# A change to a kernel

A Trainium2 kernel in raw Bass. Each change is traced through the code before it is run; then its result is given, and at the end why.

## The inputs

The reference program's inputs, by name, type and shape:

~~~text
x: float32 [128, 128, 128]
adj: float32 [128, 128, 128]
L0_gnn_Wq: float32 [128, 128]
L0_gnn_bq: float32 [128]
L0_gnn_Wk: float32 [128, 128]
L0_gnn_bk: float32 [128]
L0_gnn_Wv: float32 [128, 128]
L0_gnn_bv: float32 [128]
L0_gnn_Wo: float32 [128, 128]
L0_gnn_bo: float32 [128]
L0_ffn_Wr: float32 [128, 8]
L0_ffn_W1s: float32 [128, 512]
L0_ffn_b1s: float32 [512]
L0_ffn_W2s: float32 [512, 128]
L0_ffn_b2s: float32 [128]
L0_ffn_W1p: float32 [8, 128, 512]
L0_ffn_b1p: float32 [8, 512]
L0_ffn_W2p: float32 [8, 512, 128]
L0_ffn_b2p: float32 [8, 128]
~~~

## The kernel

This version passes the check below. Parts that the changes do not touch are left out, as marked.

~~~python
from contextlib import ExitStack
import concourse.bass as bass
from concourse import mybir
ALU = mybir.AluOpType
ACT = mybir.ActivationFunctionType
AX_X = mybir.AxisListType.X
F32 = mybir.dt.float32
U32 = mybir.dt.uint32
I32 = mybir.dt.int32
F16 = mybir.dt.float16
BF16 = mybir.dt.bfloat16
P = 128
NT = 128
GT = 4
NG = NT // GT
H = 8
HD = 16
VW = HD + 1
NEG = -9000000000000000.0
EPS = 1e-5
E = 8
EA = E + 1
FC = 4
F = FC * P
TOP = 2
SHARED = E
UT = GT * P
NU = TOP * NT * P // UT + E
ROW = P + 2
XS = 64.0
WS = 64.0
HS = 16.0
PS = 1024.0
VS = 16.0
def attention_phase(nc, ctx, d, x_res, x_rows, logits, xT_dram, slots_dram):
    def sb(name, shape, dt=F32):
        return ctx.enter_context(nc.sbuf_tensor(name, shape, dt))
    def ps(name, shape, dt=F32):
        return ctx.enter_context(nc.psum_tensor(name, shape, dt))
    def sem(name):
        return ctx.enter_context(nc.semaphore(name))
# ... lines 42 to 61 left out
    QT = sb("QT", [P, 2, GT * P])
    KT = sb("KT", [P, 2, 2, GT * P])
    V = sb("V", [P, 2, 2, GT, H, VW], F16)
# ... lines 65 to 72 left out
    x16 = sb("x16", [P, GT, 2, P], F16)
# ... lines 74 to 87 left out
    S = ps("S", [P, 4, 512])
    PT = ps("PT", [P, 2, H, P], F16)
    PV = ps("PV", [P, 512])
# ... lines 91 to 97 left out
    loaded = [sem("loaded0"), sem("loaded1")]
# ... lines 99 to 103 left out
    def wait(eng, name, count):
        if not (isinstance(count, int) and count <= 0):
            eng.wait_ge(s[name], count)
    def set_up(eng, g):
        if not isinstance(g, int):
            eng.wait_ge(prep, 4)
    def has(g, off=0, n=NG):
        return not isinstance(g, int) or 0 <= g - off < n
# ... lines 112 to 128 left out
    NCONST = 12
    nc_block = ctx.enter_context(nc.Block())
    @nc_block.sync
    def _(sp):
        for dst, src in ((ident[:], d["ident"]), (parity[:], d["parity"]), (wq[:], d["Wq"]), (wk[:], d["Wk"]),
                         (wv[:], d["Wv"]), (wo[:], d["Wo"]), (wr[:], d["Wr"]),
                         (cols[:, 0:1], d["bq"].unsqueeze(1)), (cols[:, 1:2], d["bk"].unsqueeze(1)),
                         (cols[:, 2:3], d["bv"].unsqueeze(1)),
                         (bo_rows[:], d["bo"].unsqueeze(0).to_broadcast([P, P])),
                         (no_pair[:], d["no_pair"])):
            sp.dma_start(dst, src).then_inc(consts, 16)
        def load(g, q):
            wait(sp, "mask_ready", g - 1)
            sp.dma_start(x_res[:, bass.ds(g * GT, GT), :],
                         d["x"][bass.ds(g * GT, GT)].rearrange("b t c -> t b c")).then_inc(loaded[q], 16)
            sp.dma_start(adj[:, q], d["adj"][bass.ds(g * GT, GT)].rearrange("b t c -> t b c")).then_inc(loaded[q], 16)
        def store_xT(g, q):
            wait(sp, "x2T_sb", g + 1)
            sp.dma_start(xT_dram[bass.ds(g, 1)].rearrange("o p a t -> p o a t"),
                         xT[:, q].unsqueeze(1)).then_inc(xT_stored[q], 16)
        def blank_slots(unit, n):
            sp.dma_start(slots_dram[bass.ds(unit * UT, n * UT), :].rearrange("(j p) c -> p j c", p=P),
                         blank[:].unsqueeze(1).to_broadcast([P, n * GT, ROW])).then_inc(slots_blank, 16)
        load(0, 0)
        load(1, 1)
        load(2, 0)
        load(3, 1)
        loops = NG // 2 - 2
        per_loop = NU // loops
        sp.wait_ge(blank_ready, 2)
        blank_slots(loops * per_loop, NU - loops * per_loop)
        with sp.Fori(2, NG // 2) as r:
            load(2 * r, 0)
            load(2 * r + 1, 1)
            store_xT(2 * r - 4, 0)
            store_xT(2 * r - 3, 1)
            blank_slots((r - 2) * per_loop, per_loop)
        for g in range(NG - 4, NG):
            store_xT(g, g % 2)
        sp.wait_ge(slots_blank, 16 * (loops + 1))
        sp.wait_ge(xT_stored[0], 16 * NG // 2)
        sp.wait_ge(xT_stored[1], 16 * NG // 2)
    def pair_blocks(eng, step):
        step(-1, 1)
        step(0, 0)
        step(1, 1)
        with eng.Fori(1, NG // 2 - 1) as r:
            step(2 * r, 0)
            step(2 * r + 1, 1)
        step(NG - 2, 0)
        step(NG - 1, 1)
        step(NG, 0)
        step(NG + 1, 1)
    @nc_block.gpsimd
    def _(pool):
        pool.wait_ge(consts, 16 * NCONST)
        pool.memset(ones[:], 1.0).then_inc(prep, 1)
        pool.memset(V[:, :, 1, :, :, HD:VW], 0.0)
        pool.memset(V[:, :, 0, :, :, HD:VW], VS).then_inc(prep, 1)
        pool.memset(half[:], -0.5)
        pool.memset(blank[:, 0:P], 0)
        pool.memset(blank[:, P + 1:ROW], 0).then_inc(blank_ready, 1)
        pool.tensor_copy(blank[:, P:P + 1], no_pair[:]).then_inc(blank_ready, 1)
        pool.tensor_copy(ident16[:], ident[:]).then_inc(prep, 1)
        pool.tensor_copy(identb[:], ident[:]).then_inc(prep, 1)
        def norm1(g, q):
            wait(pool, "ln1_stats", g + 1)
            wait(pool, "xT_ps", g)
            pool.tensor_tensor(rs1[:, q], ve1[:, q], half[:], ALU.pow).then_inc(s["rs1_done"], 1)
            xg = x_res[:, bass.ds(g * GT, GT), :]
            pool.wait_ge(s["rs1_done"], 1)
            pool.tensor_tensor(xc[:], xg, mv1[:, q, :, 0:1].to_broadcast([P, GT, P]),
                               ALU.subtract).then_inc(s["xc1_done"], 1)
            wait(pool, "rs1_done", g + 1)
            wait(pool, "xc1_done", g + 1)
            pool.tensor_tensor(xn[:], xc[:], rs1[:, q].unsqueeze(2).to_broadcast([P, GT, P]),
                               ALU.mult).then_inc(s["xn_ready"], 1)
            set_up(pool, g)
            wait(pool, "xn_ready", g + 1)
            if isinstance(g, int) and g == 0:
                pool.wait_ge(prep, 11)
            pool.tensor_tensor(xg, xg, out_bias[:].unsqueeze(1).to_broadcast([P, GT, P]),
                               ALU.add).then_inc(s["bias_added"], 1)
        def split(g):
            wait(pool, "ln2_stats", g + 1)
            wait(pool, "rows_kept", g)
            pool.tensor_tensor(rs2s[:], ve2[:], half[:], ALU.pow).then_inc(s["rs2_done"], 1)
            pool.tensor_tensor(xc2[:], x_res[:, bass.ds(g * GT, GT), :], mv2[:, :, 0:1].to_broadcast([P, GT, P]),
                               ALU.subtract).then_inc(s["xc2_done"], 1)
            wait(pool, "rs2_done", g + 1)
            wait(pool, "xc2_done", g + 1)
            pool.tensor_tensor(xs2[:], xc2[:], rs2s[:].unsqueeze(2).to_broadcast([P, GT, P]),
                               ALU.mult).then_inc(s["xs2_done"], 1)
            set_up(pool, g)
            wait(pool, "x2T_ps", g)
            wait(pool, "xs2_done", g + 1)
            pool.tensor_copy(x16[:, :, 0], xs2[:]).then_inc(s["hi_done"], 1)
            wait(pool, "hi_done", g + 1)
            pool.tensor_tensor(x16[:, :, 1], xs2[:], x16[:, :, 0], ALU.subtract).then_inc(s["split_done"], 1)
            set_up(pool, g)
            wait(pool, "split_done", g + 1)
            pool.tensor_copy(x_rows[:, bass.ds(g * GT, GT), :], x16[:].rearrange("p j a c -> p j (a c)"))\
                .then_inc(s["rows_kept"], 1)
        def step(g, q):
            if isinstance(g, int) and g == -1:
                norm1(0, 0)
            if has(g, 2):
                split(g - 2)
            if has(g, -2):
                norm1(g + 2, q)
        pair_blocks(pool, step)
    @nc_block.vector
    def _(dve):
        dve.wait_ge(consts, 16 * NCONST)
        dve.wait_ge(prep, 4)
        dve.tensor_scalar(wr64[:], wr[:], WS, None, ALU.mult).then_inc(prep, 1)
        dve.tensor_scalar(bv_mat[:], ones[:], cols[:, 2:3], None, ALU.mult).then_inc(prep, 1)
        dve.tensor_scalar(qb[:], cols[:, 0:1], 0.25, None, ALU.mult).then_inc(prep, 1)
        dve.tensor_scalar(kb[:], parity[:], cols[:, 1:2], None, ALU.mult).then_inc(prep, 1)
        dve.wait_ge(prep, 8)
        dve.tensor_copy(wr16[:, 0], wr64[:]).then_inc(prep, 1)
        dve.wait_ge(prep, 9)
        dve.tensor_tensor(wr16[:, 1], wr64[:], wr16[:, 0], ALU.subtract).then_inc(prep, 1)
        dve.wait_ge(bias_ps, 1)
        dve.tensor_tensor(out_bias[:], M0[:, 0:P], bo_rows[:], ALU.add).then_inc(prep, 1)
        def stats1(g, q):
            set_up(dve, g)
            dve.wait_ge(loaded[q], (g // 2 + 1) * 32 if isinstance(g, int) else (g - q) * 16 + 32)
            wait(dve, "xn_ready", g - 1)
            wait(dve, "aggr1", g)
            for j in range(GT):
                last = dve.bn_stats(bn1[:, j, :], x_res[:, g * GT + j, :])
            last.then_inc(s["bn1_done"], 1)
            wait(dve, "bn1_done", g + 1)
            if not isinstance(g, int):
                dve.memset(turn[:], 0.0)
            for j in range(GT):
                last = dve.bn_aggr(mv1[:, q, j, :], bn1[:, j, :])
            last.then_inc(s["aggr1"], 1)
            wait(dve, "aggr1", g + 1)
            dve.tensor_scalar(ve1[:, q], mv1[:, q, :, 1], EPS, None, ALU.add).then_inc(s["ln1_stats"], 1)
        def mask(g, q):
            dve.wait_ge(loaded[q], (g // 2 + 1) * 32 if isinstance(g, int) else (g - q) * 16 + 32)
            wait(dve, "s_ps", (g - 1) * GT if isinstance(g, int) else g * GT - GT)
            dve.tensor_scalar(negmask[:, q], adj[:, q], 0.0, NEG, ALU.is_le, ALU.mult).then_inc(s["mask_ready"], 1)
        def residual_and_stats2(g):
            wait(dve, "out_ps", g + 1)
            wait(dve, "bias_added", g + 1)
            xg = x_res[:, bass.ds(g * GT, GT), :]
            dve.tensor_tensor(xg, M0[:, :].rearrange("p (j c) -> p j c", j=GT), xg, ALU.add).then_inc(s["x2_done"], 1)
            set_up(dve, g)
            wait(dve, "x2_done", g + 1)
# ... lines 281 to 290 left out
            wait(dve, "aggr2", g + 1)
            dve.tensor_scalar(ve2[:], mv2[:, :, 1], EPS, 1.0 / (XS * XS), ALU.add, ALU.mult).then_inc(s["ln2_stats"], 1)
        def normalise(t, j):
            wait(dve, "pv_ps", t + 1)
# ... lines 295 to 297 left out
            if j == 0:
                wait(dve, "aT_ps", t // GT if isinstance(t, int) else t * 0 + t_group(t))
            dve.tensor_tensor(attn[:, j], PVh[:, :, 0:HD], rden[:].unsqueeze(2).to_broadcast([P, H, HD]),
                              ALU.mult).then_inc(s["norm_done"], 1)
        group_now = [0]
        def t_group(t):
            return group_now[0]
# ... lines 305 to 313 left out
        def low_probs(t, b):
            wait(dve, "p_hi", t + 1)
            dve.scalar_tensor_tensor(out=p16[:, b, 1], in0=probs[:, b], scalar=PS, in1=p16[:, b, 0],
                                     op0=ALU.mult, op1=ALU.subtract).then_inc(s["p_lo"], 1)
        def keep_low_transposed(t):
            wait(dve, "pt_ps", t + 1)
            wait(dve, "pv_ps", t)
            dve.tensor_copy(pT16[:, 1], PT[:, 1]).then_inc(s["pt_lo_sb"], 1)
        def low_values(g, q):
            wait(dve, "v_hi", g + 1)
            dve.scalar_tensor_tensor(out=V[:, q, 1, :, :, 0:HD].rearrange("p j h c -> p (j h) c"),
                                     in0=M0[:, :].rearrange("p (j c) -> p j c", c=HD), scalar=VS,
                                     in1=V[:, q, 0, :, :, 0:HD].rearrange("p j h c -> p (j h) c"),
                                     op0=ALU.mult, op1=ALU.subtract).then_inc(s["v_sb"], 1)
        def step(g, q):
            if isinstance(g, int) and g == -1:
# ... lines 330 to 355 left out
    def _(act):
        act.wait_ge(prep, 8)
        def evac(task, g, q):
            if task == "xT":
                wait(act, "xT_ps", g + 1)
                act.activation(xnT[:], M0[:, :], ACT.Copy).then_inc(s["xT_sb"], 1)
            elif task == "Q":
                wait(act, "q_ps", g + 1)
                act.activation(QT[:, q], M0[:, :], ACT.Identity, bias=qb[:], scale=0.25).then_inc(s["q_sb"], 1)
            elif task == "K":
                wait(act, "k_ps", g + 1)
                act.activation(KT[:, q, 0], M0[:, :], ACT.Identity, bias=kb[:, 0:1], scale=parity[:, 0:1])
                act.activation(KT[:, q, 1], M0[:, :], ACT.Identity, bias=kb[:, 1:2],
                               scale=parity[:, 1:2]).then_inc(s["k_sb"], 1)
            elif task == "V":
                wait(act, "v_ps", g + 1)
                act.activation(V[:, q, 0, :, :, 0:HD].rearrange("p j h c -> p (j h) c"),
                               M0[:, :].rearrange("p (j c) -> p j c", c=HD), ACT.Copy, scale=VS).then_inc(s["v_hi"], 1)
            elif task == "aT":
                wait(act, "aT_ps", g + 1)
                act.activation(attnT[:], M0[:, :], ACT.Copy).then_inc(s["aT_sb"], 1)
            elif task == "x2T":
                wait(act, "x2T_ps", g + 1)
                if not isinstance(g, int) or g >= 2:
                    act.wait_ge(xT_stored[q], g * 8 if q == 0 else (g - 1) * 8)
                act.activation(xT[:, q], M16, ACT.Copy).then_inc(s["x2T_sb"], 1)
            elif task == "lg":
                set_up(act, g)
                wait(act, "lg_ps", g + 1)
                act.activation(logits[:, bass.ds(g * GT, GT), :], M0[:, 0:GT * E].rearrange("p (j e) -> p j e", e=E),
                               ACT.Copy, scale=1.0 / (XS * WS)).then_inc(s["lg_sb"], 1)
        def slot_tasks(g, q, j):
            a, b = {0: (("xT", g + 1, 1 - q), ("Q", g + 1, 1 - q)), 1: (("K", g + 1, 1 - q), ("V", g + 1, 1 - q)),
                    2: (("x2T", g - 2, q), ("aT", g - 1, 1 - q)), 3: (("lg", g - 2, q), None)}[j]
            return a, b
        def step(g, q):
            for j in range(GT):
                t = g * GT + j
                a = slot_tasks(g, q, j)[0]
                b = slot_tasks(g, q, j - 1)[1] if j else None
                if has(t, 1, NT):
                    wait(act, "sub_done", t)
                    pr = probs[:, (j - 1) % 2]
                    act.activation(pr, pr, ACT.Exp).then_inc(s["exp_done"], 1)
                    wait(act, "exp_done", t)
                    wait(act, "pt_ps", t - 2)
                    act.activation(p16[:, (j - 1) % 2, 0], pr, ACT.Copy, scale=PS).then_inc(s["p_hi"], 1)
                if b and has(b[1]):
                    evac(*b)
                if has(a[1]):
                    evac(*a)
                if has(t, 1, NT):
                    wait(act, "pt_ps", t)
                    wait(act, "pv_ps", t - 1)
                    act.activation(pT16[:, 0], PT[:, 0], ACT.Copy).then_inc(s["pt_hi_sb"], 1)
        pair_blocks(act, step)
    @nc_block.tensor
    def _(pe):
# ... lines 414 to 459 left out
        def step(g, q):
            for j in range(GT):
# ... lines 462 to 464 left out
                if has(t, 0, NT):
# ... lines 466 to 469 left out
                    for r in range(4):
                        rows = slice(32 * r, 32 * r + 32)
                        pe.matmul(S_heads[:, r], QT[rows, q, j * P:(j + 1) * P], KT[rows, q, :, j * P:(j + 1) * P],
                                  start=True, stop=False)
                    for r in range(4):
# ... lines 475 to 489 left out
                    m0_task(*tasks[0], g)
                if has(t, 1, NT):
                    wait(pe, "p_lo", t)
                    wait(pe, "pt_hi_sb", t - 1)
                    wait(pe, "pt_lo_sb", t - 1)
                    for part in range(2):
                        for h in range(H):
                            mm = pe.transpose(PT[:, part, h], p16[:, (j - 1) % 2, part, h], ident16[:])
                    mm.then_inc(s["pt_ps"], 1)
                if has(tasks[1][1]):
                    m0_task(*tasks[1], g)
        pair_blocks(pe, step)
def router_phase(nc, ctx, d, f, logits, mask, pair_weight, pair_slot, unit_expert):
    def sb(name, shape, dt=F32):
        return ctx.enter_context(nc.sbuf_tensor(name, shape, dt))
    def sem(name):
        return ctx.enter_context(nc.semaphore(name))
    rank_key = sb("rank_key", [P, E])
    before = sb("before", [P, P])
    all_ones = sb("all_ones", [P, P])
    unit_ids = sb("unit_ids", [1, NU])
    pick1 = sb("pick1", [P, NT, E])
    pick2 = sb("pick2", [P, NT, E])
    rest = sb("rest", [P, NT, E])
    eq = sb("eq", [P, NT, E])
    run_a = rest
    run_b = logits
    m1, m2, key, diff, e2, den, slot_f = (sb(f"rt_{n}", [P, NT]) for n in "abcdefg")
    need = sb("need", [P, E])
# ... lines 519 to 526 left out
    w_scaled, w_hi, w_split = sem("w_scaled"), sem("w_hi"), sem("w_split")
    loaded, diff_ready, exp2_ready = sem("rt_loaded"), sem("diff_ready"), sem("exp2_ready")
    routed, counts_ready, totals_ready = sem("routed"), sem("counts_ready"), sem("totals_ready")
    block = ctx.enter_context(nc.Block())
    w_src = [d["W1p"][e] for e in range(E)] + [d["W1s"]] + \
            [d["W2p"][e].rearrange("(c p) d -> p c d", p=P) for e in range(E)] + \
            [d["W2s"].rearrange("(c p) d -> p c d", p=P)]
    def w_parts(n):
        return [f.w1[:, k, n] if n < EA else f.w2[:, k, n - EA].rearrange("p c d -> p (c d)") for k in range(2)]
    def wide(v):
        return v.unsqueeze(2).to_broadcast([P, NT, E])
    def over_tiles(v):
        return v.unsqueeze(1).to_broadcast([P, NT, E])
    @block.sync
    def _(sp):
        sp.dma_start(rank_key[:], d["rank_key"].unsqueeze(0).to_broadcast([P, E])).then_inc(loaded, 16)
        sp.dma_start(before[:], d["before"]).then_inc(loaded, 16)
        sp.dma_start(unit_ids[:], d["unit-ids"].unsqueeze(0)).then_inc(loaded, 16)
        for n, src in enumerate(w_src):
            if n >= FC:
                sp.wait_ge(w_split, n - FC + 1)
            st = f.hid[:, n % FC]
            dst = st if n < EA else st.rearrange("p (c d) -> p c d", c=FC)
            sp.dma_start(dst, src).then_inc(w_loaded[n % FC], 16)
    @block.scalar
    def _(act):
        for n in range(len(w_src)):
            st = f.hid[:, n % FC]
            act.wait_ge(w_loaded[n % FC], 16 * (n // FC + 1))
            act.activation(st, st, ACT.Copy, scale=WS).then_inc(w_scaled, 1)
            act.wait_ge(w_scaled, n + 1)
            act.activation(w_parts(n)[0], st, ACT.Copy).then_inc(w_hi, 1)
            if n == EA:
                act.wait_ge(diff_ready, 1)
                act.activation(e2[:], diff[:], ACT.Exp).then_inc(exp2_ready, 1)
    @block.gpsimd
    def _(pool):
        for n in range(len(w_src)):
            pool.wait_ge(w_hi, n + 1)
            pool.tensor_tensor(w_parts(n)[1], f.hid[:, n % FC], w_parts(n)[0], ALU.subtract).then_inc(w_split, 1)
    @block.tensor
    def _(pe):
        pe.wait_ge(counts_ready, 1)
        pe.matmul(totals[:, 0], before[:], run_b[:, NT - 1, :], start=True, stop=True)
        pe.matmul(totals[:, 1], all_ones[:], run_b[:, NT - 1, :], start=True, stop=True).then_inc(totals_ready, 1)
    @block.vector
    def _(dve):
        steps = [0]
        def then(ins):
            steps[0] += 1
            ins.then_inc(routed, 1)
            dve.wait_ge(routed, steps[0])
        keys = over_tiles(rank_key[:])
        dve.wait_ge(loaded, 48)
        dve.memset(all_ones[:], 1.0)
        for src, top, pick in ((logits, m1, pick1), (rest, m2, pick2)):
            then(dve.tensor_reduce(top[:], src[:], AX_X, ALU.max))
            then(dve.tensor_tensor(eq[:], src[:], wide(top[:]), ALU.is_equal))
            then(dve.tensor_tensor(eq[:], eq[:], keys, ALU.mult))
            then(dve.tensor_reduce(key[:], eq[:], AX_X, ALU.max))
            then(dve.tensor_tensor(pick[:], wide(key[:]), keys, ALU.is_equal))
            if pick is pick1:
                then(dve.scalar_tensor_tensor(out=rest[:], in0=pick1[:], scalar=-3.0e38, in1=logits[:],
                                              op0=ALU.mult, op1=ALU.add))
        dve.tensor_tensor(diff[:], m2[:], m1[:], ALU.subtract).then_inc(diff_ready, 1)
        then(dve.tensor_tensor(run_b[:], pick1[:], pick2[:], ALU.add))
        src, dst, n = run_b, run_a, 1
        while n < NT:
            dve.tensor_copy(dst[:, 0:n], src[:, 0:n])
            then(dve.tensor_tensor(dst[:, n:NT], src[:, n:NT], src[:, 0:NT - n], ALU.add))
            src, dst, n = dst, src, 2 * n
        if src is not run_b:
            then(dve.tensor_copy(run_b[:], src[:]))
        dve.tensor_copy(eq[:, 0], run_b[:, NT - 1]).then_inc(counts_ready, 1)
        dve.wait_ge(totals_ready, 1)
        then(dve.tensor_scalar(need[:], totals[:, 1], float(UT - 1), None, ALU.add))
        then(dve.tensor_copy(need_i[:], need[:]))
        then(dve.tensor_scalar(need_i[:], need_i[:], UT.bit_length() - 1, None, ALU.logical_shift_right))
        then(dve.tensor_copy(need[:], need_i[:]))
        then(dve.memset(first[:, 0:1], 0.0))
        for e in range(1, E):
            then(dve.tensor_tensor(first[:, e:e + 1], first[:, e - 1:e], need[:, e - 1:e], ALU.add))
        then(dve.tensor_tensor(last[:], first[:], need[:], ALU.add))
        then(dve.tensor_scalar(offset[:], first[:], float(UT), -1.0, ALU.mult, ALU.add))
        then(dve.tensor_tensor(offset[:], totals[:, 0], offset[:], ALU.add))
        then(dve.tensor_tensor(run_b[:], run_b[:], over_tiles(offset[:]), ALU.add))
        for k, pick in enumerate((pick1, pick2)):
            then(dve.tensor_tensor(eq[:], pick[:], run_b[:], ALU.mult))
            then(dve.tensor_reduce(slot_f[:], eq[:], AX_X, ALU.add))
            then(dve.tensor_copy(pair_slot[:, :, k], slot_f[:]))
        then(dve.tensor_tensor(passed[:], last[0:1].unsqueeze(1).to_broadcast([1, NU, E]),
                               unit_ids[:].unsqueeze(2).to_broadcast([1, NU, E]), ALU.is_le))
        then(dve.tensor_reduce(expert_f[:], passed[:], AX_X, ALU.add))
        then(dve.tensor_scalar(expert_f[:], expert_f[:], float(E - 1), None, ALU.min))
        then(dve.tensor_copy(unit_expert[:], expert_f[:]))
        dve.wait_ge(exp2_ready, 1)
        then(dve.tensor_scalar(den[:], e2[:], 1.0, None, ALU.add))
        then(dve.reciprocal(pair_weight[:, :, 0], den[:]))
        then(dve.tensor_tensor(pair_weight[:, :, 1], e2[:], pair_weight[:, :, 0], ALU.mult))
        then(dve.tensor_tensor(pick1[:], pick1[:], wide(pair_weight[:, :, 0]), ALU.mult))
        then(dve.tensor_tensor(pick2[:], pick2[:], wide(pair_weight[:, :, 1]), ALU.mult))
        then(dve.tensor_tensor(mask[:, :, 0:E], pick1[:], pick2[:], ALU.add))
        then(dve.memset(mask[:, :, E:EA], 1.0))
class Ffn:
    def __init__(self, nc, ctx):
        def ps(name, shape, dt=F32):
            return ctx.enter_context(nc.psum_tensor(name, shape, dt))
        def sb(name, shape, dt=F32):
            return ctx.enter_context(nc.sbuf_tensor(name, shape, dt))
# ... lines 636 to 643 left out
    def unit_buffers(self, nc, ctx):
        def sb(name, shape, dt=F32):
            return ctx.enter_context(nc.sbuf_tensor(name, shape, dt))
        self.turn = sb("turn", [P, 1])
        self.turn_pool = sb("turn_pool", [P, 2])
        self.h16 = sb("h16", [P, 2, 2, FC, F], F16)
        self.xT = sb("xTu", [P, 2, 2, UT], F16)
    def semaphores(self, nc, ctx, kind):
        def sem(name):
            return ctx.enter_context(nc.semaphore(f"{name}_{kind}"))
        self.xT_ready = [sem("xT_ready0"), sem("xT_ready1")]
        self.z_ps, self.gelu_done, self.hi_done, self.lo_done = sem("z_ps"), sem("gelu"), sem("hhi"), sem("hlo")
        self.y_ps, self.y_read, self.took_wait = sem("y_ps"), sem("y_read"), sem("took_wait")
    def take_wait(self, pool, n):
        if not (isinstance(n, int) and n == 0):
            pool.wait_ge(self.took_wait, n)
        pool.tensor_tensor(self.turn_pool[:, 0:1], self.turn_pool[:, 1:2], self.turn_pool[:, 1:2],
                           ALU.add).then_inc(self.took_wait, 1)
    def hidden(self, pe, u, e, b):
        for c in range(FC):
            if not (isinstance(u, int) and u == 0):
                pe.wait_ge(self.gelu_done, u * FC + (c + 1 - FC))
            for n, (k, m) in enumerate(((0, 0), (0, 1), (1, 0))):
                mm = pe.matmul(self.Z[:, c], self.w1[:, k, :, c * P:(c + 1) * P][:, e, :], self.xT[:, b, m],
                               start=n == 0, stop=n == 2)
            mm.then_inc(self.z_ps, 1)
    def output(self, pe, u, e, b):
        pe.wait_ge(self.lo_done, u * FC + FC)
        if not (isinstance(u, int) and u < 2):
            pe.wait_ge(self.y_read, u - 1)
        for j in range(GT):
            for c in range(FC):
                for n, (k, m) in enumerate(((0, 0), (0, 1), (1, 0))):
                    mm = pe.matmul(self.Y[:, b, j], self.h16[:, b, k, c, j * P:(j + 1) * P], self.w2[:, m, e, c],
                                   start=c == 0 and n == 0, stop=c == FC - 1 and n == 2)
        mm.then_inc(self.y_ps, 1)
    def activate(self, act, u, e, b):
        def hi(c):
            act.wait_ge(self.gelu_done, u * FC + c + 1)
            if c == 0 and not (isinstance(u, int) and u < 2):
                act.wait_ge(self.y_ps, u - 1)
            act.activation(self.h16[:, b, 0, c], self.hid[:, c], ACT.Copy, scale=HS).then_inc(self.hi_done, 1)
        for c in range(FC):
            act.wait_ge(self.z_ps, u * FC + c + 1)
            if not (isinstance(u, int) and u == 0):
                act.wait_ge(self.lo_done, u * FC + (c + 1 - FC))
            if c:
                hi(c - 1)
            else:
                act.activation(self.turn[:], self.b1[:, 0, 0:1], ACT.Copy)
            act.activation(self.hid[:, c], self.Z[:, c], ACT.Gelu, bias=self.b1[:, e, c:c + 1],
                           scale=1.0 / (XS * WS)).then_inc(self.gelu_done, 1)
        hi(FC - 1)
    def lows(self, dve, u, b, after=None):
        for c in range(FC):
            dve.wait_ge(self.hi_done, u * FC + c + 1)
            dve.scalar_tensor_tensor(out=self.h16[:, b, 1, c], in0=self.hid[:, c], scalar=HS,
                                     in1=self.h16[:, b, 0, c], op0=ALU.mult, op1=ALU.subtract).then_inc(self.lo_done, 1)
            if after:
                after(c)
def shared_phase(nc, ctx, d, f, x_res, x_rows, mask, pair_slot, xT_dram, slots_dram):
    def sb(name, shape, dt=F32):
        return ctx.enter_context(nc.sbuf_tensor(name, shape, dt))
    def sem(name):
        return ctx.enter_context(nc.semaphore(name))
    rows = sb("rows", [P, TOP * GT, ROW], U32)
    row_slot = sb("row_slot", [P, TOP * GT], U32)
    pair_ids = sb("pair_ids", [P, NT, TOP], U32)
    identc = sb("identc", [P, P])
    b1_rows = sb("b1_rows", [EA * FC, P])
    b2 = sb("b2", [EA, P])
    mask_u = sb("mask_u", [P, GT, EA])
    maskT = sb("maskT", [EA, UT])
    f.semaphores(nc, ctx, "s")
    c_loaded = sem("c_loaded")
    b1_ps, b1_sb = sem("b1_ps"), sem("b1_sb")
    mask_copied, mt_ps, mt_sb, bias_ps, bias_done = (sem(n) for n in ("mask_copied", "mt_ps", "mt_sb", "bi_ps", "bi_done"))
    rows_ready = sem("rows_ready")
    turn_set = sem("turn_set")
    row_sent = [sem(f"row_sent{i}") for i in range(TOP * GT)]
    block = ctx.enter_context(nc.Block())
    U = NG
    @block.sync
    def _(sp):
        sp.dma_start(identc[:], d["ident"]).then_inc(c_loaded, 16)
        sp.dma_start(b1_rows[0:E * FC], d["b1p"].rearrange("e (c p) -> (e c) p", p=P)).then_inc(c_loaded, 16)
        sp.dma_start(b1_rows[E * FC:EA * FC], d["b1s"].rearrange("(c p) -> c p", p=P)).then_inc(c_loaded, 16)
        sp.dma_start(b2[0:E], d["b2p"]).then_inc(c_loaded, 16)
        sp.dma_start(b2[E:EA], d["b2s"].unsqueeze(0)).then_inc(c_loaded, 16)
        sp.dma_start(pair_ids[:], d["pair-ids"]).then_inc(c_loaded, 16)
        def load(u, b):
            if not (isinstance(u, int) and u < 2):
                sp.wait_ge(f.z_ps, u * FC - FC)
            sp.dma_start(f.xT[:, b].unsqueeze(1), xT_dram[bass.ds(u, 1)].rearrange("o p a t -> p o a t"))\
                .then_inc(f.xT_ready[b], 16)
        load(0, 0)
        load(1, 1)
        with sp.Fori(1, U // 2) as r:
            load(2 * r, 0)
            load(2 * r + 1, 1)
    @block.gpsimd
    def _(pool):
        def send(u):
            for n in range(TOP * GT):
                if n % TOP == 0:
                    pool.wait_ge(rows_ready, u * GT + n // TOP + 1)
                    f.take_wait(pool, u * GT + n // TOP)
                pool.indirect_dma_start(slots_dram, bass.IndirectOffsetOnAxis(ap=row_slot[:, n:n + 1], axis=0),
                                        rows[:, n], None).then_inc(row_sent[n], 16)
        pool.memset(f.turn_pool[:], 0.0).then_inc(turn_set, 1)
        pool.wait_ge(turn_set, 1)
        send(0)
        with pool.Fori(1, U) as u:
            send(u)
        for n in range(TOP * GT):
            pool.wait_ge(row_sent[n], 16 * U)
    @block.tensor
    def _(pe):
        pe.wait_ge(c_loaded, 16 * 6)
        pe.transpose(f.B6[:, 0:EA * FC], b1_rows[:], identc[0:EA * FC, 0:EA * FC]).then_inc(b1_ps, 1)
        pe.wait_ge(b1_sb, 1)
        def unit(u, b):
            pe.wait_ge(mask_copied, u + 1)
            if not (isinstance(u, int) and u == 0):
                pe.wait_ge(mt_sb, u)
            for j in range(GT):
                mm = pe.transpose(f.B6[0:EA, j * P:(j + 1) * P], mask_u[:, j], identc[:])
            mm.then_inc(mt_ps, 1)
            pe.wait_ge(f.xT_ready[b], u * 8 + 16 if b == 0 else u * 8 + 8)
            f.hidden(pe, u, SHARED, b)
            pe.wait_ge(mt_sb, u + 1)
            if not (isinstance(u, int) and u == 0):
                pe.wait_ge(bias_done, u)
            for j in range(GT):
                mm = pe.matmul(f.B7[:, j * P:(j + 1) * P], maskT[:, j * P:(j + 1) * P], b2[:], start=True, stop=True)
            mm.then_inc(bias_ps, 1)
            if not (isinstance(u, int) and u == 0):
                f.output(pe, u - 1, SHARED, 1 - b)
        unit(0, 0)
        unit(1, 1)
        unit(2, 0)
        unit(3, 1)
        with pe.Fori(2, U // 2) as r:
            unit(2 * r, 0)
            unit(2 * r + 1, 1)
        f.output(pe, U - 1, SHARED, 1)
    @block.scalar
    def _(act):
        act.wait_ge(b1_ps, 1)
        act.activation(f.b1[:].rearrange("p e c -> p (e c)"), f.B6[:, 0:EA * FC], ACT.Copy).then_inc(b1_sb, 1)
        def unit(u, b):
            act.wait_ge(mt_ps, u + 1)
            if not (isinstance(u, int) and u == 0):
                act.wait_ge(bias_ps, u)
            act.activation(maskT[:], f.B6[0:EA, :], ACT.Copy).then_inc(mt_sb, 1)
            f.activate(act, u, SHARED, b)
        unit(0, 0)
        unit(1, 1)
        with act.Fori(1, U // 2) as r:
            unit(2 * r, 0)
            unit(2 * r + 1, 1)
    @block.vector
    def _(dve):
        dve.wait_ge(c_loaded, 16 * 6)
        def copy(dst, src):
            return dve.tensor_scalar(dst, src, 1.0, None, ALU.mult)
        def stage_rows(u, j):
            for k in range(TOP):
                n = j * TOP + k
                if not (isinstance(u, int) and u == 0):
                    dve.wait_ge(row_sent[n], u * 16)
                t = bass.ds(u * GT + j, 1)
                copy(rows[:, n:n + 1, 0:P].bitcast(F16), x_rows[:, t, :])
                copy(rows[:, n, P:P + 1], pair_ids[:, t, k])
                ins = copy(row_slot[:, n:n + 1], pair_slot[:, t, k])
            ins.then_inc(rows_ready, 1)
        def mask_copy(u):
            if not (isinstance(u, int) and u == 0):
                dve.wait_ge(mt_ps, u)
            copy(mask_u[:], mask[:, bass.ds(u * GT, GT), :]).then_inc(mask_copied, 1)
        def bias_add(u):
            dve.wait_ge(bias_ps, u + 1)
            xg = x_res[:, bass.ds(u * GT, GT), :]
            dve.tensor_tensor(xg, f.B7[:, :].rearrange("p (j c) -> p j c", j=GT), xg, ALU.add).then_inc(bias_done, 1)
        def add(u, b):
            dve.wait_ge(f.y_ps, u + 1)
            dve.wait_ge(bias_done, u + 1)
            xg = x_res[:, bass.ds(u * GT, GT), :].rearrange("p j c -> p (j c)")
            dve.scalar_tensor_tensor(out=xg, in0=f.Y[:, b].rearrange("p j c -> p (j c)"), scalar=1.0 / (HS * WS),
                                     in1=xg, op0=ALU.mult, op1=ALU.add).then_inc(f.y_read, 1)
        def unit(u, b):
            mask_copy(u)
            f.lows(dve, u, b, after=lambda c: stage_rows(u, c))
            bias_add(u)
            if not (isinstance(u, int) and u == 0):
                add(u - 1, 1 - b)
        dve.memset(rows[:, :, P + 1:ROW], 0)
        unit(0, 0)
        unit(1, 1)
        with dve.Fori(1, U // 2) as r:
            unit(2 * r, 0)
            unit(2 * r + 1, 1)
        add(U - 1, 1)
def routed_phase(nc, ctx, d, f, x_rows, unit_expert, slots_dram, pairs_dram):
    def sem(name):
        return ctx.enter_context(nc.semaphore(name))
    f.semaphores(nc, ctx, "r")
    spare = x_rows[:, :, :].rearrange("p t c -> p (t c)")
    NIN = 4
    slot_rows = [spare[:, 2 * n * GT * ROW:2 * (n + 1) * GT * ROW].bitcast(U32).rearrange("p (j c) -> p j c", c=ROW)
                 for n in range(NIN)]
    at = 2 * NIN * GT * ROW
    y_sb = [spare[:, at + n * 2 * UT:at + (n + 1) * 2 * UT].bitcast(F32).rearrange("p (j c) -> p j c", c=P)
            for n in range(NIN)]
    at += NIN * 2 * UT
    ident16 = spare[:, at:at + P]
    at += P
    pair_of = [spare[:, at + n * 2 * GT:at + (n + 1) * 2 * GT].bitcast(U32) for n in range(NIN)]
    numbers_kept = sem("numbers_kept")
    loaded = [sem(f"slots_in{n}") for n in range(NIN)]
    sent = [sem(f"y_sent{n}") for n in range(NIN)]
    id_loaded, id_ready, t_ps, t_sb = sem("id_loaded"), sem("id_ready"), sem("t_ps"), sem("t_sb")
    block = ctx.enter_context(nc.Block())
    U = NU
    T16 = f.B6[:, :].bitcast(F16).rearrange("p (a t) -> p a t", a=2)
    def quads(eng, unit):
        for u in range(NIN):
            unit(u, u)
        with eng.Fori(1, U // NIN - 1) as r:
            for n in range(NIN):
                unit(NIN * r + n, n)
        for n in range(NIN):
            unit(U - NIN + n, n)
    def turns(u, n):
        return (u - n) * (16 // NIN)
    def early(u, n=0):
        return isinstance(u, int) and u < n
    @block.sync
    def _(sp):
        sp.dma_start(f.hid[:, 0, 0:P], d["ident"]).then_inc(id_loaded, 16)
        def load(u, n):
            if not early(u, NIN):
                sp.wait_ge(numbers_kept, u + 1 - NIN)
            sp.dma_start(slot_rows[n], slots_dram[bass.ds(u * UT, UT), :].rearrange("(j p) c -> p j c", p=P))\
                .then_inc(loaded[n], 16)
        quads(sp, load)
    @block.gpsimd
    def _(pool):
        def send(u, n):
            pool.wait_ge(f.y_read, u + 1)
            f.take_wait(pool, u)
            for j in range(GT):
                pool.indirect_dma_start(
                    pairs_dram,
                    bass.IndirectOffsetOnAxis(ap=pair_of[n][:, j:j + 1], axis=0),
                    y_sb[n][:, j], None,
                    bounds_check=TOP * NT * P - 1, oob_is_err=False).then_inc(sent[n], 16)
        quads(pool, send)
        for n in range(NIN):
            pool.wait_ge(sent[n], 16 * GT * U // NIN)
    @block.tensor
    def _(pe):
        pe.wait_ge(id_ready, 1)
        experts = {}
        def turn(u, n):
            pe.wait_ge(loaded[n], turns(u, n) + 16)
            if not early(u, 1):
                pe.wait_ge(t_sb, u)
            for part in range(2):
                for j in range(GT):
                    mm = pe.transpose(T16[:, part, j * P:(j + 1) * P], slot_rows[n][:, j, part * P // 2:(part + 1) * P // 2].bitcast(F16),
                                      ident16)
            mm.then_inc(t_ps, 1)
        def expert(u):
            return pe.value_load(unit_expert[0:1, bass.ds(u, 1)], min_val=0, max_val=E - 1)
        turn(0, 0)
        def unit(u, n):
            if not (isinstance(u, int) and u == U - 1):
                turn(u + 1, (n + 1) % NIN)
            pe.wait_ge(t_sb, u + 1)
            f.hidden(pe, u, expert(u), n % 2)
            if not early(u, 1):
                f.output(pe, u - 1, expert(u - 1), 1 - n % 2)
        quads(pe, unit)
        f.output(pe, U - 1, expert(U - 1), 1)
    @block.scalar
    def _(act):
        def unit(u, n):
            e = act.value_load(unit_expert[0:1, bass.ds(u, 1)], min_val=0, max_val=E - 1)
            f.activate(act, u, e, n % 2)
        quads(act, unit)
    @block.vector
    def _(dve):
        dve.wait_ge(id_loaded, 16)
        dve.tensor_copy(ident16, f.hid[:, 0, 0:P]).then_inc(id_ready, 1)
        dve.wait_ge(id_ready, 1)
        def keep_xT(u, n):
            dve.wait_ge(t_ps, u + 1)
            if not early(u, 2):
                dve.wait_ge(f.z_ps, u * FC - FC)
            dve.tensor_copy(f.xT[:, n % 2], T16).then_inc(t_sb, 1)
        def keep_y(u, n):
            dve.wait_ge(f.y_ps, u + 1)
            if not early(u, NIN):
                dve.wait_ge(sent[n], turns(u, n) * GT)
            dve.tensor_scalar(y_sb[n], f.Y[:, n % 2], 1.0 / (HS * WS), None, ALU.mult).then_inc(f.y_read, 1)
        def keep_numbers(u, n):
            dve.wait_ge(t_sb, u + 1)
            if not early(u, NIN):
                dve.wait_ge(sent[n], turns(u, n) * GT)
            dve.tensor_scalar(pair_of[n], slot_rows[n][:, :, P], 1.0, None, ALU.mult).then_inc(numbers_kept, 1)
        keep_xT(0, 0)
        def unit(u, n):
            if not (isinstance(u, int) and u == U - 1):
                keep_xT(u + 1, (n + 1) % NIN)
            f.lows(dve, u, n % 2)
            keep_numbers(u, n)
            if not early(u, 1):
                keep_y(u - 1, (n - 1) % NIN)
        quads(dve, unit)
        keep_y(U - 1, NIN - 1)
def combine_phase(nc, ctx, x_res, pair_weight, pairs_dram, out):
    def sem(name):
        return ctx.enter_context(nc.semaphore(name))
    CT = 8
    NB = 3
    y = ctx.enter_context(nc.sbuf_tensor("y_pairs", [P, NB, TOP, CT, P], F32))
    loaded = [sem(f"pairs_in{n}") for n in range(NB)]
# ... lines 972 to 976 left out
    def _(sp):
        for i in range(steps):
            if i >= NB:
                sp.wait_ge(both_added, i - NB + 1)
            for k in range(TOP):
                sp.dma_start(y[:, i % NB, k], pairs[:, k, i * CT:(i + 1) * CT, :]).then_inc(loaded[i % NB], 16)
    @block.scalar
    def _(act):
        for i in range(steps):
            act.wait_ge(both_added, i + 1)
            act.dma_start(out[i * CT:(i + 1) * CT].rearrange("b t c -> t b c"),
                          x_res[:, i * CT:(i + 1) * CT, :]).then_inc(stored, 16)
        act.wait_ge(stored, 16 * steps)
    @block.vector
    def _(dve):
        for i in range(steps):
            dve.wait_ge(loaded[i % NB], 16 * TOP * (i // NB + 1))
            for k in range(TOP):
                if k:
                    dve.wait_ge(first_added, i + 1)
                for t in range(CT):
                    xt = x_res[:, i * CT + t, :]
                    ins = dve.scalar_tensor_tensor(out=xt, in0=y[:, i % NB, k, t],
                                                   scalar=pair_weight[:, i * CT + t, k:k + 1], in1=xt,
                                                   op0=ALU.mult, op1=ALU.add)
                ins.then_inc(both_added if k else first_added, 1)
def build(nc, d, out):
    xT_dram = nc.dram_tensor("xT_dram", (NG, P, 2, UT), F16).ap()
    slots_dram = nc.dram_tensor("slots_dram", (NU * UT, ROW), U32).ap()
    pairs_dram = nc.dram_tensor("pairs_dram", (TOP * NT * P, P), F32).ap()
    with ExitStack() as whole:
        def sb(name, shape, dt=F32, ctx=whole):
            return ctx.enter_context(nc.sbuf_tensor(name, shape, dt))
        x_res = sb("x_res", [P, NT, P])
        pair_weight = sb("pair_weight", [P, NT, TOP])
        with ExitStack() as mid:
            mask = sb("mask", [P, NT, EA], ctx=mid)
            pair_slot = sb("pair_slot", [P, NT, TOP], U32, ctx=mid)
            unit_expert = sb("unit_expert", [1, NU], I32, ctx=mid)
            x_rows = sb("x_rows", [P, NT, 2 * P], F16, ctx=mid)
            logits = mask[:, :, 0:E]
            with ExitStack() as ctx:
                attention_phase(nc, ctx, d, x_res, x_rows, logits, xT_dram, slots_dram)
            f = Ffn(nc, mid)
            with ExitStack() as ctx:
                router_phase(nc, ctx, d, f, logits, mask, pair_weight, pair_slot, unit_expert)
            f.unit_buffers(nc, mid)
            with ExitStack() as ctx:
                shared_phase(nc, ctx, d, f, x_res, x_rows, mask, pair_slot, xT_dram, slots_dram)
            with ExitStack() as ctx:
                routed_phase(nc, ctx, d, f, x_rows, unit_expert, slots_dram, pairs_dram)
        with ExitStack() as ctx:
            combine_phase(nc, ctx, x_res, pair_weight, pairs_dram, out)
_INS = ["x", "adj"] + ["L0_gnn_" + n for n in ("Wq", "bq", "Wk", "bk", "Wv", "bv", "Wo", "bo")] + \
       ["L0_ffn_" + n for n in ("Wr", "W1s", "b1s", "W2s", "b2s", "W1p", "b1p", "W2p", "b2p")]
def kernel(**inputs):
    import numpy as _np
    import concourse.bacc as _bacc
    from concourse import mybir as _mybir
    from concourse.bass_utils import run_bass_kernel_spmd as _run
    nc = _bacc.Bacc("TRN2", target_bir_lowering=False, num_devices=1)
    arrays = {n: _np.ascontiguousarray(inputs[n]) for n in _INS}
    arrays["ident"] = _np.eye(P, dtype=_np.float32)
    even = (_np.arange(P) % 32 < HD).astype(_np.float32)
    arrays["parity"] = _np.stack([even, 1 - even], 1)
    arrays["before"] = _np.triu(_np.ones((P, P), _np.float32), 1)
    arrays["unit-ids"] = _np.arange(NU, dtype=_np.float32)
    pair = (_np.arange(NT)[None, :, None] * P + _np.arange(P)[:, None, None]
            + _np.arange(TOP)[None, None, :] * NT * P)
    arrays["pair-ids"] = pair.astype(_np.uint32)
    arrays["no_pair"] = _np.full((P, 1), TOP * NT * P, _np.uint32)
    arrays["rank_key"] = (E - _np.arange(E)).astype(_np.float32)
    fed, d = {}, {}
    for name, a in arrays.items():
        fed[f"in_{name}_dram"] = a
        d[name.split("_")[-1] if name in _INS else name] = nc.dram_tensor(
            f"in_{name}_dram", a.shape, _mybir.dt.from_np(a.dtype), kind="ExternalInput").ap()
    out = nc.dram_tensor("out_0_dram", (NT, P, P), _mybir.dt.float32, kind="ExternalOutput").ap()
    build(nc, d, out)
    r = _run(nc, [fed], core_ids=[0])
    return r.results[0]["out_0_dram"]
~~~

## The check

Each version is built for the chip and then run in the instruction-level simulator with its race detector on. The run must end, and the outputs must be finite and agree with the reference within bounds. A version can fail by a data race, a semaphore race, a deadlock, NaN or inf, wrong values, a read of memory that it has not written, or a refusal by the build. The simulator fills memory that was never written with NaN and refuses most reads of bytes that still belong to an earlier tile.

## Change 1, to the kernel above

~~~diff
--- before.py
+++ after.py
@@ -227,7 +227,7 @@
             pool.tensor_tensor(x16[:, :, 1], xs2[:], x16[:, :, 0], ALU.subtract).then_inc(s["split_done"], 1)
             set_up(pool, g)
             wait(pool, "split_done", g + 1)
-            pool.tensor_copy(x_rows[:, bass.ds(g * GT, GT), :], x16[:].rearrange("p j a c -> p j (a c)"))\
+            pool.tensor_copy(x_rows[:, bass.ds(g * GT, GT), 0:2 * P], x16[:].rearrange("p j a c -> p j (a c)"))\
                 .then_inc(s["rows_kept"], 1)
         def step(g, q):
             if isinstance(g, int) and g == -1:
@@ -499,7 +499,7 @@
                 if has(tasks[1][1]):
                     m0_task(*tasks[1], g)
         pair_blocks(pe, step)
-def router_phase(nc, ctx, d, f, logits, mask, pair_weight, pair_slot, unit_expert):
+def router_phase(nc, ctx, d, f, logits, mask, pair_weight, pair_slot, unit_expert, row_words):
     def sb(name, shape, dt=F32):
         return ctx.enter_context(nc.sbuf_tensor(name, shape, dt))
     def sem(name):
@@ -539,6 +539,7 @@
         return v.unsqueeze(1).to_broadcast([P, NT, E])
     @block.sync
     def _(sp):
+        sp.dma_start(row_words[:, :, P:P + 2], d["row-ids"]).then_inc(loaded, 16)
         sp.dma_start(rank_key[:], d["rank_key"].unsqueeze(0).to_broadcast([P, E])).then_inc(loaded, 16)
         sp.dma_start(before[:], d["before"]).then_inc(loaded, 16)
         sp.dma_start(unit_ids[:], d["unit-ids"].unsqueeze(0)).then_inc(loaded, 16)
@@ -577,7 +578,7 @@
             ins.then_inc(routed, 1)
             dve.wait_ge(routed, steps[0])
         keys = over_tiles(rank_key[:])
-        dve.wait_ge(loaded, 48)
+        dve.wait_ge(loaded, 64)
         dve.memset(all_ones[:], 1.0)
         for src, top, pick in ((logits, m1, pick1), (rest, m2, pick2)):
             then(dve.tensor_reduce(top[:], src[:], AX_X, ALU.max))
@@ -694,21 +695,16 @@
             act.activation(self.hid[:, c], self.Z[:, c], ACT.Gelu, bias=self.b1[:, e, c:c + 1],
                            scale=1.0 / (XS * WS)).then_inc(self.gelu_done, 1)
         hi(FC - 1)
-    def lows(self, dve, u, b, after=None):
+    def lows(self, dve, u, b):
         for c in range(FC):
             dve.wait_ge(self.hi_done, u * FC + c + 1)
             dve.scalar_tensor_tensor(out=self.h16[:, b, 1, c], in0=self.hid[:, c], scalar=HS,
                                      in1=self.h16[:, b, 0, c], op0=ALU.mult, op1=ALU.subtract).then_inc(self.lo_done, 1)
-            if after:
-                after(c)
-def shared_phase(nc, ctx, d, f, x_res, x_rows, mask, pair_slot, xT_dram, slots_dram):
+def shared_phase(nc, ctx, d, f, x_res, row_words, mask, pair_slot, xT_dram, slots_dram):
     def sb(name, shape, dt=F32):
         return ctx.enter_context(nc.sbuf_tensor(name, shape, dt))
     def sem(name):
         return ctx.enter_context(nc.semaphore(name))
-    rows = sb("rows", [P, TOP * GT, ROW], U32)
-    row_slot = sb("row_slot", [P, TOP * GT], U32)
-    pair_ids = sb("pair_ids", [P, NT, TOP], U32)
     identc = sb("identc", [P, P])
     b1_rows = sb("b1_rows", [EA * FC, P])
     b2 = sb("b2", [EA, P])
@@ -718,9 +714,9 @@
     c_loaded = sem("c_loaded")
     b1_ps, b1_sb = sem("b1_ps"), sem("b1_sb")
     mask_copied, mt_ps, mt_sb, bias_ps, bias_done = (sem(n) for n in ("mask_copied", "mt_ps", "mt_sb", "bi_ps", "bi_done"))
-    rows_ready = sem("rows_ready")
-    turn_set = sem("turn_set")
-    row_sent = [sem(f"row_sent{i}") for i in range(TOP * GT)]
+    ids_moved = sem("ids_moved")
+    NS = 8
+    row_sent = [sem(f"row_sent{i}") for i in range(NS)]
     block = ctx.enter_context(nc.Block())
     U = NG
     @block.sync
@@ -730,7 +726,6 @@
         sp.dma_start(b1_rows[E * FC:EA * FC], d["b1s"].rearrange("(c p) -> c p", p=P)).then_inc(c_loaded, 16)
         sp.dma_start(b2[0:E], d["b2p"]).then_inc(c_loaded, 16)
         sp.dma_start(b2[E:EA], d["b2s"].unsqueeze(0)).then_inc(c_loaded, 16)
-        sp.dma_start(pair_ids[:], d["pair-ids"]).then_inc(c_loaded, 16)
         def load(u, b):
             if not (isinstance(u, int) and u < 2):
                 sp.wait_ge(f.z_ps, u * FC - FC)
@@ -743,23 +738,22 @@
             load(2 * r + 1, 1)
     @block.gpsimd
     def _(pool):
-        def send(u):
-            for n in range(TOP * GT):
-                if n % TOP == 0:
-                    pool.wait_ge(rows_ready, u * GT + n // TOP + 1)
-                    f.take_wait(pool, u * GT + n // TOP)
-                pool.indirect_dma_start(slots_dram, bass.IndirectOffsetOnAxis(ap=row_slot[:, n:n + 1], axis=0),
-                                        rows[:, n], None).then_inc(row_sent[n], 16)
-        pool.memset(f.turn_pool[:], 0.0).then_inc(turn_set, 1)
-        pool.wait_ge(turn_set, 1)
-        send(0)
-        with pool.Fori(1, U) as u:
-            send(u)
-        for n in range(TOP * GT):
-            pool.wait_ge(row_sent[n], 16 * U)
+        for k in range(TOP):
+            for t in range(NT):
+                n = k * NT + t
+                if n >= NS:
+                    pool.wait_ge(row_sent[n % NS], 16 * (n // NS))
+                pool.indirect_dma_start(slots_dram, bass.IndirectOffsetOnAxis(ap=pair_slot[:, t, k:k + 1], axis=0),
+                                        row_words[:, t, :], None).then_inc(row_sent[n % NS], 16)
+            for m in range(NS):
+                pool.wait_ge(row_sent[m], 16 * (k + 1) * NT // NS)
+            if k + 1 < TOP:
+                pool.tensor_tensor(row_words[:, :, P:P + 1], row_words[:, :, P:P + 1], row_words[:, :, P + 1:P + 2],
+                                   ALU.add).then_inc(ids_moved, 1)
+                pool.wait_ge(ids_moved, 1)
     @block.tensor
     def _(pe):
-        pe.wait_ge(c_loaded, 16 * 6)
+        pe.wait_ge(c_loaded, 16 * 5)
         pe.transpose(f.B6[:, 0:EA * FC], b1_rows[:], identc[0:EA * FC, 0:EA * FC]).then_inc(b1_ps, 1)
         pe.wait_ge(b1_sb, 1)
         def unit(u, b):
@@ -804,23 +798,11 @@
             unit(2 * r + 1, 1)
     @block.vector
     def _(dve):
-        dve.wait_ge(c_loaded, 16 * 6)
-        def copy(dst, src):
-            return dve.tensor_scalar(dst, src, 1.0, None, ALU.mult)
-        def stage_rows(u, j):
-            for k in range(TOP):
-                n = j * TOP + k
-                if not (isinstance(u, int) and u == 0):
-                    dve.wait_ge(row_sent[n], u * 16)
-                t = bass.ds(u * GT + j, 1)
-                copy(rows[:, n:n + 1, 0:P].bitcast(F16), x_rows[:, t, :])
-                copy(rows[:, n, P:P + 1], pair_ids[:, t, k])
-                ins = copy(row_slot[:, n:n + 1], pair_slot[:, t, k])
-            ins.then_inc(rows_ready, 1)
+        dve.wait_ge(c_loaded, 16 * 5)
         def mask_copy(u):
             if not (isinstance(u, int) and u == 0):
                 dve.wait_ge(mt_ps, u)
-            copy(mask_u[:], mask[:, bass.ds(u * GT, GT), :]).then_inc(mask_copied, 1)
+            dve.tensor_scalar(mask_u[:], mask[:, bass.ds(u * GT, GT), :], 1.0, None, ALU.mult).then_inc(mask_copied, 1)
         def bias_add(u):
             dve.wait_ge(bias_ps, u + 1)
             xg = x_res[:, bass.ds(u * GT, GT), :]
@@ -833,11 +815,10 @@
                                      in1=xg, op0=ALU.mult, op1=ALU.add).then_inc(f.y_read, 1)
         def unit(u, b):
             mask_copy(u)
-            f.lows(dve, u, b, after=lambda c: stage_rows(u, c))
+            f.lows(dve, u, b)
             bias_add(u)
             if not (isinstance(u, int) and u == 0):
                 add(u - 1, 1 - b)
-        dve.memset(rows[:, :, P + 1:ROW], 0)
         unit(0, 0)
         unit(1, 1)
         with dve.Fori(1, U // 2) as r:
@@ -1013,16 +994,17 @@
             mask = sb("mask", [P, NT, EA], ctx=mid)
             pair_slot = sb("pair_slot", [P, NT, TOP], U32, ctx=mid)
             unit_expert = sb("unit_expert", [1, NU], I32, ctx=mid)
-            x_rows = sb("x_rows", [P, NT, 2 * P], F16, ctx=mid)
+            x_rows = sb("x_rows", [P, NT, 2 * ROW], F16, ctx=mid)
+            row_words = x_rows[:, :, :].rearrange("p t c -> p (t c)").bitcast(U32).rearrange("p (t c) -> p t c", c=ROW)
             logits = mask[:, :, 0:E]
             with ExitStack() as ctx:
                 attention_phase(nc, ctx, d, x_res, x_rows, logits, xT_dram, slots_dram)
             f = Ffn(nc, mid)
             with ExitStack() as ctx:
-                router_phase(nc, ctx, d, f, logits, mask, pair_weight, pair_slot, unit_expert)
+                router_phase(nc, ctx, d, f, logits, mask, pair_weight, pair_slot, unit_expert, row_words)
             f.unit_buffers(nc, mid)
             with ExitStack() as ctx:
-                shared_phase(nc, ctx, d, f, x_res, x_rows, mask, pair_slot, xT_dram, slots_dram)
+                shared_phase(nc, ctx, d, f, x_res, row_words, mask, pair_slot, xT_dram, slots_dram)
             with ExitStack() as ctx:
                 routed_phase(nc, ctx, d, f, x_rows, unit_expert, slots_dram, pairs_dram)
         with ExitStack() as ctx:
@@ -1041,9 +1023,8 @@
     arrays["parity"] = _np.stack([even, 1 - even], 1)
     arrays["before"] = _np.triu(_np.ones((P, P), _np.float32), 1)
     arrays["unit-ids"] = _np.arange(NU, dtype=_np.float32)
-    pair = (_np.arange(NT)[None, :, None] * P + _np.arange(P)[:, None, None]
-            + _np.arange(TOP)[None, None, :] * NT * P)
-    arrays["pair-ids"] = pair.astype(_np.uint32)
+    token = _np.arange(NT)[None, :] * P + _np.arange(P)[:, None]
+    arrays["row-ids"] = _np.stack([token, _np.full((P, NT), NT * P)], 2).astype(_np.uint32)
     arrays["no_pair"] = _np.full((P, 1), TOP * NT * P, _np.uint32)
     arrays["rank_key"] = (E - _np.arange(E)).astype(_np.float32)
     fed, d = {}, {}
~~~

### Trace

1. The diff in order.
 - `split`: the `x_rows` destination becomes columns `0:2 * P` of a wider row.
 - `router_phase`: new argument `row_words`; a DMA of `d["row-ids"]` into words `P:P + 2`; the `loaded` wait goes from 48 to 64.
 - `lows`: the `after` callback is gone.
 - `shared_phase` allocations: `rows`, `row_slot`, `pair_ids`, `rows_ready` and `turn_set` are gone; `ids_moved`, `NS` and 8 `row_sent` semaphores stand there.
 - `shared_phase` sync: the `pair_ids` load is gone.
 - `shared_phase` gpsimd: `send`, its `take_wait` calls and the `f.turn_pool` memset are replaced by 256 unrolled indirect DMAs and one integer add.
 - `shared_phase` tensor and vector: the `c_loaded` wait becomes 16 * 5; `stage_rows` and the `rows` memset go; `mask_copy` is written inline.
 - `build` and `kernel`: `x_rows` is `[P, NT, 2 * ROW]`, `row_words` is its U32 view, and `pair-ids` becomes `row-ids`.

2. Row layout. `2 * ROW` is 260 F16 values, 520 bytes, or 130 U32 words. `x_rows[..., 0:2 * P]` fills 512 bytes, words 0 to 127. The new DMA fills words 128 and 129. `row_words` flattens, bitcasts and splits with `c=ROW`: 128 * 260 F16 is 16640 words, and 16640 / 130 is 128. The shapes agree and the writes do not overlap.

3. The router load. Is `row-ids` found, and does it land before use? The name is not in `_INS`, so the key is `"row-ids"`. It stacks two `[P, NT]` arrays on axis 2, giving `[P, NT, 2]` uint32, the same dtype as the destination. There are four DMAs on `loaded`, 16 each, and `dve.wait_ge(loaded, 64)` needs all of them. One 8-byte run per partition and tile makes 16384 runs, 1024 on each of 16 engines; the Trainium skill's DMA page puts the limit for a sync-issued DMA at 65,535 per engine. The DVE wait precedes the end of the router block, hence the shared phase.

4. Space. `x_rows` grows by 128 * 8 = 1024 bytes per partition. The shared phase sheds 4160 + 32 + 1024 bytes, so it shrinks on balance. The router and attention phases grow by 1024. Buffers of both phases, and of `__init__`, are left out, so neither total can be formed; the small growth is left there.

5. The sends, k = 0. For t = 0 to 7 there is no wait, and each DMA has its own semaphore. At n = 8, `pool.wait_ge(row_sent[0], 16)` meets only DMA 0's full increment. At n = 60 the wait is `row_sent[4] >= 112`, the seven sends n = 4, 12, ..., 52. At n = 127 it is `row_sent[7] >= 240`, fifteen sends. Each semaphore therefore has one DMA in flight at most. The closing loop waits for 16 * 1 * 128 // 8 = 256 on each, and 16 sends per semaphore give 256. For k = 1, n = 128 waits for 256, already met; the last waits need 512, and 32 sends give it. No increment can be confused with another.

6. The id update. Could the add overwrite words that a DMA still reads? All eight semaphores are at 256 first, so every source has been read. Then `row_words[:, :, P:P + 1]` takes token + 16384 in U32; the Trainium skill's GPSIMD page gives an exact integer add when inputs and output share one 32-bit integer dtype. The largest value is 32767. `pool.wait_ge(ids_moved, 1)` orders the second round after it. This matches the old ids, t * P + p + k * NT * P. Word 129 now carries 16384 instead of 0, but the routed phase reads words 0 to 127 and word `P` only.

7. Offsets and targets. `pair_slot[:, t, k:k + 1]` is `[P, 1]` U32, written in the router by `tensor_copy(pair_slot[:, :, k], slot_f[:])`. The slots are distinct rows, and `slots_dram` was blanked with a wait on `slots_blank`. Data and offset are both static access patterns.

8. The removed vector work. `stage_rows` waited only on `row_sent` to reuse `rows`; neither buffer is used any more. `lows` still waits for `hi_done` and increments `lo_done`. Five DMAs remain on `c_loaded` (`identc`, two for `b1_rows`, two for `b2`), so 16 * 5 is exact for PE and DVE. The routed call `f.lows(dve, u, n % 2)` passes no callback. `copy` has no remaining caller in the phase.

9. The removed gpsimd lines. The block lost `pool.memset(f.turn_pool[:], 0.0)` together with `turn_set`. Who else writes `turn_pool`? `unit_buffers` only allocates it: `self.turn_pool = sb("turn_pool", [P, 2])`. It is created after the router, so neither the left-out `__init__` nor the left-out router lines, both earlier, can have written this tensor. `take_wait` writes only column `0:1`.

10. Is `take_wait` still called? The shared calls are gone, but `routed_phase` keeps, in its `send`, `pool.wait_ge(f.y_read, u + 1)` and `f.take_wait(pool, u)`. At u = 0 the wait on `took_wait` is skipped, and the instruction is `pool.tensor_tensor(self.turn_pool[:, 0:1], self.turn_pool[:, 1:2], self.turn_pool[:, 1:2], ALU.add)`. It reads column 1, which nothing has written in this version. Formerly the shared memset, one block earlier, covered both columns.

11. Could the bytes be harmless? The value goes only to column 0, which no output reads, so no wrong result would spread. But the buffer is allocated where the closed attention and router tensors lay; its bytes either hold such a tensor's data or were never written. The check refuses both kinds of read. Nothing in `unit(0, ..)` to `unit(3, ..)` of the routed phase avoids it: `quads(pool, send)` starts with `send(0, 0)`.

12. The rest of the routed phase. `spare` has 33280 F16 values per partition; 4160 for `slot_rows`, 4096 for `y_sb`, 128 and 32 fit. The shared sends from these bytes are all waited for before the block ends.

13. Weighing. The new sends, counts and id arithmetic close. The one fault is the lost initialisation of `turn_pool`, read on every schedule at the first routed `take_wait`. Forecast: refusal of a read of unwritten or stale memory; a NaN report for that add is the less likely form.

Verdict before the run: it reads memory that it has not written, or goes out of bounds (chance of passing: 5 in 100).

### Result

The version read memory that it had not written, or went out of bounds.

~~~text
RuntimeError: Attempt to read data for sbuf tensor turn_pool (id: 88) accessed memory that's potentially conflicting with
  - before (line 504, 
~~~

## Trying a fix

Steps 9 to 11 found this fault: the message names `turn_pool` and, on its cut list, the router's `before` (line 504). A repair that leaves `take_wait` as it is must write column 1 before routed `take_wait`; the shared pool block can do so while keeping the new sends.

~~~diff
--- before.py
+++ after.py
@@ -739,4 +739,5 @@
     @block.gpsimd
     def _(pool):
+        pool.memset(f.turn_pool[:], 0.0).then_inc(ids_moved, 1)
         for k in range(TOP):
             for t in range(NT):
@@ -751,5 +752,5 @@
                 pool.tensor_tensor(row_words[:, :, P:P + 1], row_words[:, :, P:P + 1], row_words[:, :, P + 1:P + 2],
                                    ALU.add).then_inc(ids_moved, 1)
-                pool.wait_ge(ids_moved, 1)
+                pool.wait_ge(ids_moved, 2)
     @block.tensor
     def _(pe):
~~~

The memset covers both columns of `turn_pool` one block before the routed phase reads column 1. Its increment shares `ids_moved`, so the wait after the id add rises to 2 and counts the memset and the add, one each; the add runs once, at k = 0. No space is added. The remaining risk is a fault in the routed phase or the final values that the refusal hid; the traced ids and send counts make it small. Chance of passing: 88 in 100.

The patched version passed the check.

The run confirms the cause; the patched version was not run on a chip. The patch cures the fault: column 1 of `turn_pool` is written before the routed phase reads it, and the new sends stay. By the code a memset in the routed gpsimd block, ahead of `quads(pool, send)` and with a wait of its own, would also do; that was not run.

## Why change 1 failed

The deciding rule is the check's: it refuses most reads of bytes that still belong to an earlier tile, an input of a `tensor_tensor` among them. Before the change, the memset of `turn_pool` in the shared phase protected the later `take_wait`.

On a chip the sum would go only to column 0, which nothing printed reads, so by the code only the checker objects; not run.

The trace in hindsight. The forecast was right, and steps 9 to 11 decided it. Recounts hold: 16 sends per semaphore per round give 256, then 512; four router loads give 64; five constant loads give 80; ids reach 32767. Step 11 left open whether the bytes were stale or unwritten; the message settles it as stale. Step 4 rested on left-out allocations. The patched version settles the send loop and the id add under the simulator only.

To carry over. When a rewritten block drops the first write of a buffer that outlives the block, look for every later read of those bytes, whether direct or through a shared helper such as `take_wait` here.
